# Pacing of the source-row gathers on the gpsimd queue in the second edge pass (`edges1`)

A Trainium2 kernel in raw Bass, reviewed for correctness before it was run.

## The reference

~~~python
import numpy as np
import jax
import jax.numpy as jnp
def _softmax(x, axis=-1):
    return jax.nn.softmax(x, axis=axis)
def _gelu(x):
    return jax.nn.gelu(x, approximate=True)
def _silu(x):
    return jax.nn.silu(x)
def _sigmoid(x):
    return jax.nn.sigmoid(x)
def _layernorm(x, axis=-1, eps=1e-05):
    m = jnp.mean(x, axis=axis, keepdims=True)
    v = jnp.var(x, axis=axis, keepdims=True)
    return (x - m) / jnp.sqrt(v + eps)
def _scatter_add(tgt, idx, src, axis=0):
    return tgt.at[idx].add(src)
def _segment_sum(src, seg, n):
    return jax.ops.segment_sum(src, seg, n)
kernel_name = 'mk_gnn_resnorm_d2_gnn_r8_7307f8'
def setup_inputs(seed: int=0):
    np.random.seed(seed)
    _w = jnp.asarray
    def _rec_inputs():
        import jax
        import jax.numpy as jnp
        _gk = jax.random.key(seed)
        x = -0.0005121 + 1.001 * jax.random.normal(jax.random.fold_in(_gk, 1), (12500, 160), jnp.float32)
        src = jax.random.randint(jax.random.fold_in(_gk, 2), (200000,), 0, 12500, jnp.int32)
        dst = jnp.minimum((12500 * jax.random.uniform(jax.random.fold_in(_gk, 3), (200000,)) ** 2.0).astype(jnp.int32), 99999)
        _o = jnp.argsort(dst, stable=True)
        src = src[_o]
        dst = dst[_o]
        edge_attr_16 = jax.random.uniform(jax.random.fold_in(_gk, 12), (200000, 16), jnp.float32, 0.0, 1)
        edge_attr_4 = 0.000898722 + 1.00012 * jax.random.normal(jax.random.fold_in(_gk, 13), (200000, 4), jnp.float32)
        node_vec1 = jax.random.uniform(jax.random.fold_in(_gk, 15), (12500, 1), jnp.float32, 0.0, 1)
        return (x, src, dst, edge_attr_16, edge_attr_4, node_vec1)
    x, src, dst, edge_attr_16, edge_attr_4, node_vec1 = _rec_inputs()
    def _L0_gnn_setup():
        import jax, jax.numpy as jnp
        import numpy as np
        N, E = (2500, 40000)
        CS, CV = (64, 32)
        AS_, AV, H = (16, 8, 4)
        NB = 16
        SQRT3 = 1.7320508075688772
        SQRT2 = 1.4142135623730951
        EPS = 1e-05
        def _cg_tp(s, v, y0, y1, w_ss, w_sv, w_vs, w_vv0, w_vv1):
            out_s = jnp.concatenate([w_ss * s * y0[:, None], w_vv0 * (jnp.einsum('eci,ei->ec', v, y1) / SQRT3)], axis=-1)
            out_v = jnp.concatenate([(w_sv * s)[:, :, None] * y1[:, None, :], (w_vs * jnp.ones_like(v[..., 0]))[..., None] * v * y0[:, None, None], (w_vv1 * jnp.ones_like(v[..., 0]))[..., None] * (jnp.cross(v, y1[:, None, :]) / SQRT2)], axis=1)
            return (out_s, out_v)
        def _equiv_layernorm(s, v, gamma_s, beta_s, gamma_v):
            mu = jnp.mean(s, axis=-1, keepdims=True)
            var = jnp.var(s, axis=-1, keepdims=True)
            s_n = (s - mu) * jax.lax.rsqrt(var + EPS) * gamma_s + beta_s
            rms = jnp.sqrt(jnp.mean(jnp.sum(v * v, axis=-1), axis=-1, keepdims=True) + EPS)
            v_n = v / rms[..., None] * gamma_v[None, :, None]
            return (s_n, v_n)
        key = jax.random.key(seed)
        ks = jax.random.split(key, 26)
        def rn(k, shape, fan):
            return jax.random.normal(k, shape, jnp.float32) / np.sqrt(fan)
        D1S, D1V = (CS + CV, CS + 2 * CV)
        WN = 2 * CS + 3 * CV
        inp = {'node': jax.random.normal(ks[0], (N, CS + 3 * CV), jnp.float32), 'edge_index': jax.random.randint(ks[1], (2, E), 0, N, jnp.int64 if jax.config.jax_enable_x64 else jnp.int32), 'rbf': jax.random.uniform(ks[2], (E, NB), jnp.float32), 'rsh': jax.random.normal(ks[3], (E, 4), jnp.float32), 'gamma_s': jnp.ones((CS,), jnp.float32), 'beta_s': jnp.zeros((CS,), jnp.float32), 'gamma_v': jnp.ones((CV,), jnp.float32), 'Ws_src': rn(ks[4], (CS, CS), CS), 'Wv_src': rn(ks[5], (CV, CV), CV), 'Ws_dst': rn(ks[6], (CS, CS), CS), 'Wv_dst': rn(ks[7], (CV, CV), CV), 'W_rbf': rn(ks[8], (NB, WN), NB), 'W_alpha': rn(ks[9], (D1S, H * AS_), D1S), 'alpha_dot': rn(ks[10], (1, H, AS_), AS_), 'Ws_val': rn(ks[11], (D1S, CS), D1S), 'Wv_val': rn(ks[12], (D1V, CV), D1V), 'Wg': rn(ks[13], (CS, CV), CS), 'w2_ss': rn(ks[14], (CS,), 1), 'w2_sv': rn(ks[15], (CS,), 1), 'w2_vs': rn(ks[16], (CV,), 1), 'w2_vv0': rn(ks[17], (CV,), 1), 'w2_vv1': rn(ks[18], (CV,), 1), 'Ws_vlin': rn(ks[19], (D1S, H * AS_), D1S), 'Wv_vlin': rn(ks[20], (D1V, H * AV), D1V), 'Wps': rn(ks[21], (H * AS_, CS), H * AS_), 'Wpv': rn(ks[22], (H * AV, CV), H * AV)}
        return inp
    _L0_gnn_all = _L0_gnn_setup()
    _L0_gnn_in = {k: v for k, v in _L0_gnn_all.items() if k in ('gamma_s', 'beta_s', 'gamma_v', 'Ws_src', 'Wv_src', 'Ws_dst', 'Wv_dst', 'W_rbf', 'W_alpha', 'alpha_dot', 'Ws_val', 'Wv_val', 'Wg', 'w2_ss', 'w2_sv', 'w2_vs', 'w2_vv0', 'w2_vv1', 'Ws_vlin', 'Wv_vlin', 'Wps', 'Wpv')}
    del _L0_gnn_all
    def _L1_gnn_setup():
        import jax, jax.numpy as jnp
        import numpy as np
        N = 2500
        E = 40000
        MUL0 = 64
        MUL1 = 32
        FC_IN = 16
        FC_H = 64
        WNUM = 192
        key = jax.random.key(seed)
        ks = jax.random.split(key, 16)
        return {'x': jax.random.normal(ks[0], (N, MUL0 + 3 * MUL1), jnp.float32), 'node_attr': jnp.ones((N, 1), jnp.float32), 'edge_scalars': jax.random.normal(ks[1], (E, FC_IN), jnp.float32), 'edge_attr_sh': jax.random.normal(ks[2], (E, 4), jnp.float32), 'edge_src': jax.random.randint(ks[3], (E,), 0, N), 'edge_dst': jax.random.randint(ks[4], (E,), 0, N), 'Wfc1': jax.random.normal(ks[5], (FC_IN, FC_H), jnp.float32), 'Wfc2': jax.random.normal(ks[6], (FC_H, WNUM), jnp.float32), 'Wsc0': jax.random.normal(ks[7], (MUL0, MUL0), jnp.float32), 'Wsc1': jax.random.normal(ks[8], (MUL1, MUL1), jnp.float32), 'Wl1_0': jax.random.normal(ks[9], (MUL0, MUL0), jnp.float32), 'Wl1_1': jax.random.normal(ks[10], (MUL1, MUL1), jnp.float32), 'Wl2_s': jax.random.normal(ks[11], (MUL0 + MUL1, MUL0), jnp.float32), 'Wl2_v': jax.random.normal(ks[12], (MUL0 + MUL1, MUL1), jnp.float32), 'Wa': 0.1 * jax.random.normal(ks[13], (MUL0 + MUL1, 1), jnp.float32)}
    _L1_gnn_all = _L1_gnn_setup()
    _L1_gnn_in = {k: v for k, v in _L1_gnn_all.items() if k in ('Wfc1', 'Wfc2', 'Wsc0', 'Wsc1', 'Wl1_0', 'Wl1_1', 'Wl2_s', 'Wl2_v', 'Wa')}
    del _L1_gnn_all
    return {'x': x, 'src': src, 'dst': dst, 'edge_attr_16': edge_attr_16, 'edge_attr_4': edge_attr_4, 'node_vec1': node_vec1, 'L0_gnn_gamma_s': _L0_gnn_in['gamma_s'], 'L0_gnn_beta_s': _L0_gnn_in['beta_s'], 'L0_gnn_gamma_v': _L0_gnn_in['gamma_v'], 'L0_gnn_Ws_src': _L0_gnn_in['Ws_src'], 'L0_gnn_Wv_src': _L0_gnn_in['Wv_src'], 'L0_gnn_Ws_dst': _L0_gnn_in['Ws_dst'], 'L0_gnn_Wv_dst': _L0_gnn_in['Wv_dst'], 'L0_gnn_W_rbf': _L0_gnn_in['W_rbf'], 'L0_gnn_W_alpha': _L0_gnn_in['W_alpha'], 'L0_gnn_alpha_dot': _L0_gnn_in['alpha_dot'], 'L0_gnn_Ws_val': _L0_gnn_in['Ws_val'], 'L0_gnn_Wv_val': _L0_gnn_in['Wv_val'], 'L0_gnn_Wg': _L0_gnn_in['Wg'], 'L0_gnn_w2_ss': _L0_gnn_in['w2_ss'], 'L0_gnn_w2_sv': _L0_gnn_in['w2_sv'], 'L0_gnn_w2_vs': _L0_gnn_in['w2_vs'], 'L0_gnn_w2_vv0': _L0_gnn_in['w2_vv0'], 'L0_gnn_w2_vv1': _L0_gnn_in['w2_vv1'], 'L0_gnn_Ws_vlin': _L0_gnn_in['Ws_vlin'], 'L0_gnn_Wv_vlin': _L0_gnn_in['Wv_vlin'], 'L0_gnn_Wps': _L0_gnn_in['Wps'], 'L0_gnn_Wpv': _L0_gnn_in['Wpv'], 'L1_gnn_Wfc1': _L1_gnn_in['Wfc1'], 'L1_gnn_Wfc2': _L1_gnn_in['Wfc2'], 'L1_gnn_Wsc0': _L1_gnn_in['Wsc0'], 'L1_gnn_Wsc1': _L1_gnn_in['Wsc1'], 'L1_gnn_Wl1_0': _L1_gnn_in['Wl1_0'], 'L1_gnn_Wl1_1': _L1_gnn_in['Wl1_1'], 'L1_gnn_Wl2_s': _L1_gnn_in['Wl2_s'], 'L1_gnn_Wl2_v': _L1_gnn_in['Wl2_v'], 'L1_gnn_Wa': _L1_gnn_in['Wa']}
def reference(x, src, dst, edge_attr_16, edge_attr_4, node_vec1, L0_gnn_gamma_s, L0_gnn_beta_s, L0_gnn_gamma_v, L0_gnn_Ws_src, L0_gnn_Wv_src, L0_gnn_Ws_dst, L0_gnn_Wv_dst, L0_gnn_W_rbf, L0_gnn_W_alpha, L0_gnn_alpha_dot, L0_gnn_Ws_val, L0_gnn_Wv_val, L0_gnn_Wg, L0_gnn_w2_ss, L0_gnn_w2_sv, L0_gnn_w2_vs, L0_gnn_w2_vv0, L0_gnn_w2_vv1, L0_gnn_Ws_vlin, L0_gnn_Wv_vlin, L0_gnn_Wps, L0_gnn_Wpv, L1_gnn_Wfc1, L1_gnn_Wfc2, L1_gnn_Wsc0, L1_gnn_Wsc1, L1_gnn_Wl1_0, L1_gnn_Wl1_1, L1_gnn_Wl2_s, L1_gnn_Wl2_v, L1_gnn_Wa):
    import jax
    import jax.numpy as jnp
    def _L0_gnn_ref(node, rbf, rsh, gamma_s, beta_s, gamma_v, Ws_src, Wv_src, Ws_dst, Wv_dst, W_rbf, W_alpha, alpha_dot, Ws_val, Wv_val, Wg, w2_ss, w2_sv, w2_vs, w2_vv0, w2_vv1, Ws_vlin, Wv_vlin, Wps, Wpv, edge_index):
        import jax, jax.numpy as jnp
        import numpy as np
        N, E = (2500, 40000)
        CS, CV = (64, 32)
        AS_, AV, H = (16, 8, 4)
        NB = 16
        SQRT3 = 1.7320508075688772
        SQRT2 = 1.4142135623730951
        EPS = 1e-05
        def _cg_tp(s, v, y0, y1, w_ss, w_sv, w_vs, w_vv0, w_vv1):
            out_s = jnp.concatenate([w_ss * s * y0[:, None], w_vv0 * (jnp.einsum('eci,ei->ec', v, y1) / SQRT3)], axis=-1)
            out_v = jnp.concatenate([(w_sv * s)[:, :, None] * y1[:, None, :], (w_vs * jnp.ones_like(v[..., 0]))[..., None] * v * y0[:, None, None], (w_vv1 * jnp.ones_like(v[..., 0]))[..., None] * (jnp.cross(v, y1[:, None, :]) / SQRT2)], axis=1)
            return (out_s, out_v)
        def _equiv_layernorm(s, v, gamma_s, beta_s, gamma_v):
            mu = jnp.mean(s, axis=-1, keepdims=True)
            var = jnp.var(s, axis=-1, keepdims=True)
            s_n = (s - mu) * jax.lax.rsqrt(var + EPS) * gamma_s + beta_s
            rms = jnp.sqrt(jnp.mean(jnp.sum(v * v, axis=-1), axis=-1, keepdims=True) + EPS)
            v_n = v / rms[..., None] * gamma_v[None, :, None]
            return (s_n, v_n)
        n = node.shape[0]
        e = rsh.shape[0]
        s = node[:, :CS]
        v = node[:, CS:].reshape(n, CV, 3)
        s_n, v_n = _equiv_layernorm(s, v, gamma_s, beta_s, gamma_v)
        src, dst = (edge_index[0], edge_index[1])
        msg_s = (s_n @ Ws_src)[src] + (s_n @ Ws_dst)[dst]
        msg_v = jnp.einsum('ncx,cd->ndx', v_n, Wv_src)[src] + jnp.einsum('ncx,cd->ndx', v_n, Wv_dst)[dst]
        y0, y1 = (rsh[:, 0], rsh[:, 1:4])
        w1 = rbf @ W_rbf
        m1_s, m1_v = _cg_tp(msg_s, msg_v, y0, y1, w1[:, :CS], w1[:, CS:2 * CS], w1[:, 2 * CS:2 * CS + CV], w1[:, 2 * CS + CV:2 * CS + 2 * CV], w1[:, 2 * CS + 2 * CV:])
        a = (m1_s @ W_alpha).reshape(e, H, AS_)
        a = jnp.where(a > 0, a, 0.2 * a)
        a = jnp.sum(a * alpha_dot, axis=-1, keepdims=True)
        amax = jax.ops.segment_max(a, dst, num_segments=n)
        amax = jnp.where(jnp.isfinite(amax), amax, 0.0)
        ex = jnp.exp(a - amax[dst])
        den = jax.ops.segment_sum(ex, dst, num_segments=n)
        alpha = ex / (den[dst] + 1e-16)
        val_s = m1_s @ Ws_val
        val_v = jnp.einsum('ecx,cd->edx', m1_v, Wv_val)
        val_v = val_v * jax.nn.sigmoid(val_s @ Wg)[..., None]
        val_s = jax.nn.sigmoid(val_s)
        m2_s, m2_v = _cg_tp(val_s, val_v, y0, y1, w2_ss, w2_sv, w2_vs, w2_vv0, w2_vv1)
        hs = (m2_s @ Ws_vlin).reshape(e, H, AS_)
        hv = jnp.einsum('ecx,cd->edx', m2_v, Wv_vlin).reshape(e, H, AV, 3)
        h = jnp.concatenate([hs, hv.reshape(e, H, AV * 3)], axis=-1)
        agg = jax.ops.segment_sum(alpha * h, dst, num_segments=n)
        agg_s = agg[:, :, :AS_].reshape(n, H * AS_)
        agg_v = agg[:, :, AS_:].reshape(n, H * AV, 3)
        out = node + jnp.concatenate([agg_s @ Wps, jnp.einsum('ncx,cd->ndx', agg_v, Wpv).reshape(n, CV * 3)], axis=-1)
        return out
    def _L1_gnn_ref(x, node_attr, edge_scalars, edge_attr_sh, edge_src, edge_dst, Wfc1, Wfc2, Wsc0, Wsc1, Wl1_0, Wl1_1, Wl2_s, Wl2_v, Wa):
        import jax, jax.numpy as jnp
        import numpy as np
        N = 2500
        E = 40000
        MUL0 = 64
        MUL1 = 32
        FC_IN = 16
        FC_H = 64
        WNUM = 192
        n = x.shape[0]
        x0 = x[:, :MUL0]
        x1 = x[:, MUL0:].reshape(n, MUL1, 3)
        a = node_attr
        h = jax.nn.silu(edge_scalars @ (Wfc1 / jnp.sqrt(jnp.float32(FC_IN))))
        w = h @ (Wfc2 / jnp.sqrt(jnp.float32(FC_H)))
        w0 = w[:, :64]
        w1 = w[:, 64:128]
        w2 = w[:, 128:160]
        w3 = w[:, 160:192]
        inv8 = 1.0 / jnp.sqrt(jnp.float32(MUL0))
        inv32 = 1.0 / jnp.sqrt(jnp.float32(MUL1))
        sc = jnp.concatenate([x0 @ Wsc0 * a * inv8, (jnp.einsum('num,uv->nvm', x1, Wsc1) * a[..., None] * inv32).reshape(n, 3 * MUL1)], axis=1)
        f0 = x0 @ Wl1_0 * a * inv8
        f1 = jnp.einsum('num,uv->nvm', x1, Wl1_1) * a[..., None] * inv32
        e0 = f0[edge_src]
        e1 = f1[edge_src]
        sh0 = edge_attr_sh[:, :1]
        sh1 = edge_attr_sh[:, 1:4]
        mid0 = w0 * e0 * sh0
        mid1 = w3 * jnp.einsum('eum,em->eu', e1, sh1) / jnp.sqrt(3.0)
        mid2 = w1[:, :, None] * e0[:, :, None] * sh1[:, None, :]
        mid3 = w2[:, :, None] * e1 * sh0[:, :, None]
        cnt = jnp.clip(jax.ops.segment_sum(jnp.ones(edge_dst.shape, x.dtype), edge_dst, num_segments=n), 1.0)
        def smean(v):
            s = jax.ops.segment_sum(v, edge_dst, num_segments=n)
            return s / cnt.reshape((n,) + (1,) * (v.ndim - 1))
        n0, n1 = (smean(mid0), smean(mid1))
        n2, n3 = (smean(mid2), smean(mid3))
        scal = jnp.concatenate([n0, n1], axis=1)
        vec = jnp.concatenate([n2, n3], axis=1)
        inv96 = 1.0 / jnp.sqrt(jnp.float32(MUL0 + MUL1))
        alpha = scal @ Wa * a * inv96
        out_s = scal @ Wl2_s * a * inv96
        out_v = jnp.einsum('num,uv->nvm', vec, Wl2_v) * a[..., None] * inv96
        conv = jnp.concatenate([out_s, out_v.reshape(n, 3 * MUL1)], axis=1)
        return sc + alpha * conv
    edge_index = jnp.stack([src, dst])
    x = _layernorm(x + _L0_gnn_ref(x, edge_attr_16, edge_attr_4, L0_gnn_gamma_s, L0_gnn_beta_s, L0_gnn_gamma_v, L0_gnn_Ws_src, L0_gnn_Wv_src, L0_gnn_Ws_dst, L0_gnn_Wv_dst, L0_gnn_W_rbf, L0_gnn_W_alpha, L0_gnn_alpha_dot, L0_gnn_Ws_val, L0_gnn_Wv_val, L0_gnn_Wg, L0_gnn_w2_ss, L0_gnn_w2_sv, L0_gnn_w2_vs, L0_gnn_w2_vv0, L0_gnn_w2_vv1, L0_gnn_Ws_vlin, L0_gnn_Wv_vlin, L0_gnn_Wps, L0_gnn_Wpv, edge_index), axis=-1)
    x = _layernorm(x + _L1_gnn_ref(x, node_vec1, edge_attr_16, edge_attr_4, src, dst, L1_gnn_Wfc1, L1_gnn_Wfc2, L1_gnn_Wsc0, L1_gnn_Wsc1, L1_gnn_Wl1_0, L1_gnn_Wl1_1, L1_gnn_Wl2_s, L1_gnn_Wl2_v, L1_gnn_Wa), axis=-1)
    return x
_drawn_inputs = setup_inputs
def setup_inputs(seed=0):
    import zlib
    import numpy as np
    out = dict(_drawn_inputs(seed))
    spreads = {'L0_gnn_gamma_s': (1.0, 0.6), 'L0_gnn_beta_s': (0.0, 0.8), 'L0_gnn_gamma_v': (1.0, 0.6)}
    factors = {'L0_gnn_w2_vv1': 2.671,
     'L1_gnn_Wfc1': 8.0,
     'L1_gnn_Wfc2': 8.0,
     'L1_gnn_Wl1_0': 8.0,
     'L1_gnn_Wl1_1': 8.0,
     'L1_gnn_Wl2_s': 8.0,
     'L1_gnn_Wl2_v': 8.0,
     'L1_gnn_Wa': 8.0,
     'L1_gnn_Wsc0': 5.012,
     'L1_gnn_Wsc1': 4.271}
    for name, (base, spread) in spreads.items():
        noise = np.random.default_rng([zlib.crc32(name.encode()), seed]).standard_normal(out[name].shape)
        drawn = base * np.exp(spread * noise) if base else spread * noise
        out[name] = jnp.asarray(drawn.astype(out[name].dtype))
    for name, factor in factors.items():
        out[name] = (out[name] * factor).astype(out[name].dtype)
    return out
~~~

## The kernel before

This version passed the check below.

Parts that the change does not touch are left out, as marked.

~~~python
import math
from contextlib import ExitStack
import numpy as np
import concourse.bass as bass
from concourse import mybir
P = 128
TILES = 4
GROUP = TILES * P
RING = 4
CS, CV = 64, 32
D = CS + 3 * CV
HEADS, AS, AV = 4, 16, 8
HW = AS + 3 * AV
HROW = HEADS * (HW + 1)
WN = 2 * CS + 3 * CV
WE = 192
SPARE = 2 * RING
SEG_TILES = 16
CHUNK = 7
PAIRS = ((0, 0), (1, 0), (2, 0), (0, 1), (1, 1), (0, 2))
PARTS_OF_PAIRS = (3, 2, 1)
BASIS = 16 * len(PAIRS)
JOINTS = ((0, 4), (4, CHUNK))
ITEMS = CHUNK + len(JOINTS)
MID = CS + CV
ACC1 = 4 * MID
EPS = 1e-5
FAR = 1.0e38
# ... lines 29 to 31 left out
ALU = mybir.AluOpType
ACT = mybir.ActivationFunctionType
AX = mybir.AxisListType.X
ENGINE = mybir.EngineType
# ... lines 36 to 59 left out
def constants(nc, ident, iota):
    with ExitStack() as ctx:
        made = ctx.enter_context(nc.semaphore("const_made"))
        iota_i = ctx.enter_context(nc.sbuf_tensor("iota_i", [P, P], I32))
# ... lines 64 to 72 left out
def staircase(nc, ctx, name, first_dst, units, blocks, unit_row, slot_row, b128, keep, until_row, block_row, ident, banks, room):
# ... lines 74 to 78 left out
    def sb(n, shape, dt=F32):
        return ctx.enter_context(nc.sbuf_tensor(f"{name}_{n}", shape, dt))
# ... lines 81 to 95 left out
    loaded = ctx.enter_context(nc.semaphore(f"{name}_loaded"))
    patterns = ctx.enter_context(nc.semaphore(f"{name}_patterns"))
    done = ctx.enter_context(nc.semaphore(f"{name}_dve"))
    summed = ctx.enter_context(nc.semaphore(f"{name}_summed"))
# ... lines 100 to 194 left out
def prepare(nc, rbf_d, basis_d, xn, table_src, table_dst, w, ident, issued):
# ... lines 196 to 202 left out
    with ExitStack() as ctx:
        def sb(n, shape, dt=F32):
            return ctx.enter_context(nc.sbuf_tensor(f"t_{n}", shape, dt))
        def sem(n):
            return ctx.enter_context(nc.semaphore(f"t_{n}"))
# ... lines 208 to 221 left out
        pt = [ctx.enter_context(nc.psum_tensor(f"t_pt{i}", [P, 512], F32)) for i in range(2)]
        po = [ctx.enter_context(nc.psum_tensor(f"t_po{i}", [P, 512], F32)) for i in range(2)]
# ... lines 224 to 229 left out
        NORMED = 17
        SPREADS = 9
        ROOT_AT = 4
        LAST_PART_AT, WHOLE_AT, MIDDLE_PART_AT = 1, 2, 5
# ... lines 234 to 246 left out
        def copied(n):
            return 1 if isinstance(n, int) and n == 0 else n * 2
        def moved(n):
            return n * 2 + (3 if not isinstance(n, int) or n < items - 1 else 2)
# ... lines 251 to 254 left out
        def _(sp):
# ... lines 256 to 266 left out
            def store(c, r):
                if isinstance(c, int) and c < 0:
                    return
                sp.wait_ge(taken, moved(c * ITEMS + ITEMS - 1))
                sp.dma_start(sv[c], o[:, r, :, 0:D]).then_inc(stored[r], 16)
                sp.dma_start(dv[c], o[:, r, :, D:2 * D]).then_inc(stored[r], 16)
            def store_parts(c, r, at):
                if isinstance(c, int) and c < 0:
                    return
                sp.wait_ge(rounded, c * 3 + 3)
# ... lines 277 to 416 left out
def edges(nc, walk, idx_d, y_d, rbf_d, table_src, table_dst, h_d, w, ident, logits, issued, dst_windows, dst_i, windows_in):
    groups = idx_d.shape[0]
    T = TILES
    HD = HEADS * AS
    with ExitStack() as ctx:
        def sb(n, shape, dt=F32):
            return ctx.enter_context(nc.sbuf_tensor(f"e_{n}", shape, dt))
        def psum(n, size=512):
            return ctx.enter_context(nc.psum_tensor(f"e_{n}", [P, size], F32))
        def sem(n):
            return ctx.enter_context(nc.semaphore(f"e_{n}"))
# ... lines 428 to 472 left out
        LIN, VS = CV, CV + HEADS
        VX = VS + CV
# ... lines 475 to 477 left out
        HS = 3 * CV
        HA, HL = HS + HD, HS + HD + CV
        weights, zeroed, scaled, setup, ones_set = (sem("weights"), sem("zeroed"), sem("scaled"), sem("setup"),
                                                    sem("ones_set"))
        idx_in, y_in, rbf_in, gathered = ([sem(f"{n}{r}") for r in range(RING)]
                                          for n in ("idx_in", "y_in", "rbf_in", "gathered"))
        stored = [sem(f"stored{r}") for r in range(2)]
        parted, stacked = sem("parted"), sem("stacked")
# ... lines 486 to 500 left out
        FIRST, SECOND, THIRD = 14, 9, 2
# ... lines 502 to 507 left out
        def turn(u, second_tp, k):
            if second_tp:
                return u * 6 + ((5 if isinstance(u, int) and u == groups - 1 else 9) + k)
            return k + 1 if isinstance(u, int) and u == 0 else u * 6 + (k - 1)
        def rounds(engine, body):
            for r in range(RING):
# ... lines 514 to 552 left out
        def _(sp):
# ... lines 554 to 561 left out
            def load(u, r, i):
                at = u * GROUP if isinstance(u, int) else sp.snap(u * GROUP)
                if not isinstance(u, int) or u >= RING:
                    wait(sp, gathered[r], i * 32 * T)
                    sp.dma_start(idx[:, r, :], idx_d[u]).then_inc(idx_in[r], 16)
                wait(sp, radial, u - (RING - 1))
# ... lines 568 to 571 left out
        def _(pool):
# ... lines 573 to 575 left out
            def gather(u, r, i):
# ... lines 577 to 581 left out
                for side, (table, into) in enumerate(((table_src, g_src), (table_dst, g_dst))):
                    if side == 1 and (not isinstance(u, int) or u >= RING):
                        wait(pool, gated, u - RING)
                        pool.sem_inc(issued, 1)
                    for t in range(T):
                        c = side * T + t
                        pool.indirect_dma_start(
                            out=into[:, r, t, :], out_offset=None, in_=table,
                            in_offset=bass.IndirectOffsetOnAxis(ap=idx[:, r, c:c + 1], axis=0),
                        ).then_inc(gathered[r], 16)
            def body(u, r, i):
                gather(u + 3, (r + 3) % RING, i + (r + 3) // RING)
# ... lines 594 to 781 left out
        def _(dve):
# ... lines 783 to 812 left out
            def message(u, r, i):
                dve.wait_ge(gathered[r], (i + 1) * 32 * T)
                wait(dve, first, u * FIRST)
                message_of_tile(r, 0)
# ... lines 817 to 949 left out
def softmax(nc, dst_i, windows_in, logits, ident, sums):
# ... lines 951 to 953 left out
    with ExitStack() as ctx:
        def sb(n, shape, dt=F32):
            return ctx.enter_context(nc.sbuf_tensor(f"s_{n}", shape, dt))
        def sem(n):
            return ctx.enter_context(nc.semaphore(f"s_{n}"))
# ... lines 959 to 967 left out
        IN = 4
        ps_in = [ctx.enter_context(nc.psum_tensor(f"s_in{i}", [P, 512], F32)) for i in range(IN)]
        ps_out = [ctx.enter_context(nc.psum_tensor(f"s_out{i}", [P, 512], F32)) for i in range(2)]
        ps_c = ctx.enter_context(nc.psum_tensor("s_c", [P, 512], F32))
# ... lines 972 to 977 left out
        AHEAD_SCANNED, BEFORE_MARKED, BEFORE_CARRIED = 3 + HEADS, 6 + HEADS, 12 + HEADS
        AFTER_MARKED, AFTER_CARRIED = 15 + 2 * HEADS, 19 + 2 * HEADS
        CENTRED = [AFTER_CARRIED + n for n in (4, 6, 9, 12)]
# ... lines 981 to 1111 left out
def reduce_values(nc, h_d, unit_row, b128, until_row, block_row, dst_tiles, weights_of_edges, sums, blocks, iota):
    steps = b128.shape[1]
    groups = h_d.shape[0]
    T = TILES
    PAIR = 2
    UNITS = PAIR * RING
    with ExitStack() as ctx:
        def sb(n, shape, dt=F32):
            return ctx.enter_context(nc.sbuf_tensor(f"r_{n}", shape, dt))
        def sem(n):
            return ctx.enter_context(nc.semaphore(f"r_{n}"))
# ... lines 1123 to 1127 left out
        ps = [ctx.enter_context(nc.psum_tensor(f"r_ps{i}", [P, 512], F32)) for i in range(RING)]
        count_ps = ctx.enter_context(nc.psum_tensor("r_count_ps", [P, 512], F32))
# ... lines 1130 to 1132 left out
        EARLY = 2
# ... lines 1134 to 1269 left out
def middle(nc, xn, sums, factor_d, table, resid_d, idx_d, sources, sources_in, w, w1, ident, issued):
    chunks = xn.shape[0] // P // CHUNK
    with ExitStack() as ctx:
        def sb(n, shape, dt=F32):
            return ctx.enter_context(nc.sbuf_tensor(f"m_{n}", shape, dt))
        def sem(n):
            return ctx.enter_context(nc.semaphore(f"m_{n}"))
# ... lines 1277 to 1289 left out
        pt = [ctx.enter_context(nc.psum_tensor(f"m_pt{i}", [P, 512], F32)) for i in range(2)]
        po = [ctx.enter_context(nc.psum_tensor(f"m_po{i}", [P, 512], F32)) for i in range(2)]
# ... lines 1292 to 1295 left out
        AVERAGE, NORM, COMPLETE = 7, 4 + 4 * CHUNK, 3
        SPREAD = 3 + 2 * CHUNK
        ROOT_AT, FIRST_ROOT_AT, LAST_ROOT_AT = 2, 4, 5
# ... lines 1299 to 1313 left out
        def base(c):
            return c * ITEMS if isinstance(c, int) and c < 2 else (c - 1) * (2 * ITEMS)
        def rows_base(c):
            if isinstance(c, int) and c >= chunks - 2:
                return (chunks - 1) * 2 * ITEMS + (c - (chunks - 2)) * ITEMS
            return (c + 1) * (2 * ITEMS) + ITEMS
        def copied(n):
            return 1 if isinstance(n, int) and n == 0 else n * 2
        def moved(n):
            return n * 2 + (3 if not isinstance(n, int) or n < chunks * ITEMS * 2 - 1 else 2)
# ... lines 1324 to 1356 left out
        def _(act):
# ... lines 1358 to 1376 left out
            def averages(c, r):
                def move(k, bank):
# ... lines 1379 to 1383 left out
                    return nc.scalar.activation(proj[:, r, first:end, P:D],
                                                bank[:, 0:lanes_of(k)].rearrange("p (b f) -> p b f", f=CV), ACT.Copy)
                first_one = isinstance(c, int) and c == 1
                items(base(c), r if isinstance(c, int) and c < 2 else 0, move,
                       FIRST_ROOT_AT if first_one else None, 0)
            def rows(c, r, j, parity, root_at, of, last=False):
# ... lines 1390 to 1414 left out
        def _(pe):
# ... lines 1416 to 1446 left out
            def averages(c, r, turn_next):
                items(base(c), r if isinstance(c, int) and c < 2 else 0,
                      lambda k, slot: turn_average(c, r, k, slot), turn_next, wp_a, wp_b, 1)
            def rows(c, r, parity, turn_next):
# ... lines 1451 to 1485 left out
                    into = part.rearrange("p b (h k) -> p b k h", h=HEADS)
                    from_sums = of_sums[:, :, lo * HEADS:(lo + size) * HEADS].rearrange("p b (k h) -> p b k h", h=HEADS)
                    d.up(nc.vector.tensor_tensor(into, from_sums, bc(den[:], 2, size), ALU.mult))
                assert d.n == AVERAGE
            def normalise(c, r, j, between):
                if not within(c):
                    return
                d = Count(normed, c, NORM)
                dve.wait_ge(taken, moved(base(c) + ITEMS - 1))
                dve.wait_ge(x_in[r], (j + 1) * 16)
                dve.wait_ge(averaged, (c + 1) * AVERAGE)
                wait(dve, normed, c * NORM)
                wait(dve, completed, (c - 1) * COMPLETE)
                d.up(nc.vector.tensor_copy(count[1][:, r], count[0][:, r]))
                dve.wait_ge(normed, d.up(nc.vector.scalar_tensor_tensor(z[:], x[:, r], 2.0, proj[:, r], ALU.mult,
                                                                        ALU.add)))
                norm_steps(nc, dve, issued, d, z, tuples, moments, stat, root, rinv, rooted, c,
                           ((x1[:, r], 0, P), (x1_last[:, r], P, D)), between)
                assert d.n == NORM
            def complete(c, r):
                if not within(c):
                    return
                d = Count(completed, c, COMPLETE)
                dve.wait_ge(taken, moved(rows_base(c) + ITEMS - 1))
                dve.wait_ge(normed, (c + 1) * NORM)
                d.up(nc.vector.tensor_tensor(rest[:, r, :, 0:P], x1[:, r], o[:, r, :, D:D + P], ALU.add))
                d.up(nc.vector.tensor_tensor(rest[:, r, :, P:D], x1_last[:, r], o[:, r, :, D + P:2 * D], ALU.add))
                d.up(nc.vector.tensor_copy(rest[:, r, :, D], count[1][:, r]))
                assert d.n == COMPLETE
            def body(c, r, j):
                def next_average():
                    average(c + 1, 1 - r, j + r)
                if within(c - 1):
                    normalise(c - 1, 1 - r, j - 1 + r, next_average)
                else:
                    next_average()
                complete(c - 2, r)
            average(0, 0, 0)
            in_pairs_between(dve, chunks, body)
            normalise(chunks - 1, 1, chunks // 2 - 1, lambda: None)
            complete(chunks - 2, 0)
            complete(chunks - 1, 1)
def edges1(nc, idx_d, y_d, rbf_d, table, unit_row, slot_row, b128, keep, until_row, sources, sources_in, w1, iota, room, sums_d, issued):
    steps = b128.shape[1]
    groups = idx_d.shape[0]
    T = TILES
    HALF = GROUP // 2
    AHEAD = 2
    PARTS = 8
    UNITS = PARTS * RING
    with ExitStack() as ctx:
        def sb(n, shape, dt=F32):
            return ctx.enter_context(nc.sbuf_tensor(f"f_{n}", shape, dt))
        def sem(n):
            return ctx.enter_context(nc.semaphore(f"f_{n}"))
        def ring_sem(n, size):
            return [sem(f"{n}{r}") for r in range(size)]
        free = room[:].rearrange("p a b -> p (a b)")
        def of_room(at, *shape):
            part = free[:, at:at + math.prod(shape)]
            names = "xyz"[:len(shape)]
            return part.rearrange(f"p ({' '.join(names)}) -> p {' '.join(names)}", **dict(zip(names, shape)))
        W0, W2, W1, W3 = 0, CS, CS + CV, 2 * CS + CV
        turn_row = sb("turn_row", [1, steps], I32)
        unit_back = sb("unit_back", [1, steps], I32)
        slot_back = sb("slot_back", [1, steps], I32)
        until_back = sb("until_back", list(until_row.shape), I32)
        turned_round = sem("turned_round")
        w_1, rest_1, w_2 = sb("w_1", [16, CS]), sb("rest_1", [16, CS]), sb("w_2", [P, WE])
        parts_1, stack_1 = sb("parts_1", [16, 3, CS], BF16), sb("stack_1", [BASIS, CS], BF16)
        src, dst = sb("src", [P, PARTS, RING * T], I32), sb("dst", [P, RING, T], I32)
        y, rbf = sb("y", [P, RING, T, 6]), sb("rbf", [BASIS, RING, GROUP], BF16)
        rows_of_units = sb("e", [P, UNITS * T, D])
        hidden = sb("hidden", [P, 2, HALF])
        ey = sb("ey", [P, T, 3, CV])
        dot = sb("dot", [P, T, CV])
        we = sb("we", [P, T, CS])
        q = of_room(0, RING, T, ACC1)
        rel = sb("rel", [P, 2, T])
        apart = of_room(RING * T * (ACC1 + P), 2, T, P)
        onehot = of_room(RING * T * ACC1, RING, T, P)
        b128_back = of_room(RING * T * (ACC1 + P) + 2 * T * P + RING * ACC1, steps)
        keep_back = of_room(RING * T * (ACC1 + P) + 2 * T * P + RING * ACC1 + steps, steps)
        acc = of_room(RING * T * (ACC1 + P) + 2 * T * P, RING, ACC1)
        ps_h = [ctx.enter_context(nc.psum_tensor(f"f_ps_h{i}", [P, 512], F32)) for i in range(2)]
        ps_w = [ctx.enter_context(nc.psum_tensor(f"f_ps_w{i}", [P, 1024], F32)) for i in range(2)]
        of_tiles = [ps[:].rearrange("p (t k) -> p t k", t=T) for ps in ps_w]
        y_of_tiles = [ps[:, :, WE:WE + 3] for ps in of_tiles]
        ps_a = [ctx.enter_context(nc.psum_tensor(f"f_ps_a{i}", [P, 512], F32)) for i in range(2)]
        weights, scaled, parted, stacked = sem("weights"), sem("scaled"), sem("parted"), sem("stacked")
        attrs_in, rbf_in, stored = (ring_sem(n, RING) for n in ("attrs_in", "rbf_in", "stored"))
        gathered = ring_sem("gathered", RING)
        hid, silu, radial, weighted, product, hot, multiplied, added, copied, landed = (
            sem(n) for n in ("hid", "silu", "radial", "weighted", "product", "hot", "multiplied", "added", "copied",
                             "landed"))
        near = sem("near")
        PRODUCT = 8
        def rounds(engine, body, size=steps):
            for r in range(RING):
                body(r, r, 0)
            last = size // RING - 1
            with engine.Fori(1, last) as i:
                for r in range(RING):
                    body(i * RING + r, r, i)
            for r in range(RING):
                body(last * RING + r, r, last)
        def numbered_rounds(engine, load, body, size=steps):
            given = load(0)
            for r in range(RING):
                body(r, r, 0, given[r])
            last = size // RING - 1
            with engine.Fori(1, last) as i:
                given = load(i * RING)
                for r in range(RING):
                    body(i * RING + r, r, i, given[r])
            given = load(last * RING)
            for r in range(RING):
                body(last * RING + r, r, last, given[r])
        def present(s):
            return not isinstance(s, int) or 0 <= s < steps
        def ahead(r, i, by):
            return (r + by) % RING, i + (r + by) // RING
        block = ctx.enter_context(nc.Block())
        @block.sync
        def _(sp):
            sp.dma_start(w_1[:], w1["Wfc1"]).then_inc(weights, 16)
            for half in range(2):
                into = w_2[half * CS:(half + 1) * CS]
                for at, source, n in ((W0, 0, CS), (W2, 2 * CS, CV), (W1, CS, CS), (W3, 2 * CS + CV, CV)):
                    sp.dma_start(into[:, at:at + n], w1["Wfc2"][:, source:source + n]).then_inc(weights, 16)
            sp.wait_ge(parted, 5)
            stack_weight(sp, parts_1, stack_1, stacked)
            sp.wait_ge(turned_round, 6)
            def units(s):
                return numbers(nc, ENGINE.SP, unit_back, s, groups - 1)
            def body(s, r, i, unit):
                at = sp.snap(unit * GROUP)
                wait(sp, hid, s - (RING - 1))
                load_basis(sp, rbf[:, r, :], rbf_d, at, rbf_in[r])
                wait(sp, weighted, s - (RING - 1))
                sp.dma_start(y[:, r], y_d[unit]).then_inc(attrs_in[r], 16)
                wait(sp, near, (s - (RING - 1)) * 2)
                sp.dma_start(dst[:, r, :], idx_d[unit][:, T:2 * T]).then_inc(attrs_in[r], 16)
            numbered_rounds(sp, units, body)
        @block.gpsimd
        def _(pool):
            pool.wait_ge(sources_in, 16)
            def tell(r, part):
                pool.wait_ge(gathered[r], (part + 1) * 16 * T)
                pool.sem_inc(landed, 1)
            def copy(u, place):
                nc.gpsimd.tensor_copy(src[:, place, :],
                                      sources[:, bass.ds((groups - RING - u) * T, RING * T)]).then_inc(copied, 1)
            def fetch(part, place, first, last=False):
                u = part * RING
                pool.wait_ge(copied, part + 1)
                pool.sem_inc(issued, 1)
                for r in range(RING):
                    if not first:
                        until = pool.value_load(until_back[0:1, bass.ds(u - UNITS + r, 1)], min_val=1, max_val=steps)
                        pool.wait_ge(product, until * PRODUCT)
                        pool.sem_inc(issued, 1)
                    before = part if r else part - 1
                    started = r > 0 or not first or place > 0
                    if started:
                        tell((r - 1) % RING, before)
                    for t in range(T):
                        at = (RING - 1 - r) * T + t
                        pool.indirect_dma_start(
                            out=rows_of_units[:, (place * RING + r) * T + t, :], out_offset=None, in_=table,
                            in_offset=bass.IndirectOffsetOnAxis(ap=src[:, place, at:at + 1], axis=0),
                        ).then_inc(gathered[r], 16)
                    if r == 1 and not last:
                        copy(u + RING, (place + 1) % PARTS)
            parts = groups // RING
            turns = parts // PARTS
            copy(0, 0)
            for place in range(PARTS):
                fetch(place, place, True)
            pool.wait_ge(turned_round, 6)
            with pool.Fori(1, turns) as turn:
                for place in range(PARTS):
                    fetch(turn * PARTS + place, place, False)
            for part in range(turns * PARTS, parts):
                fetch(part, part % PARTS, False, part == parts - 1)
            tell(RING - 1, parts - 1)
        @block.tensor
        def _(pe):
            pe.wait_ge(scaled, 1)
            pe.wait_ge(stacked, 16 * len(PAIRS))
            def hidden_layer(s, r, i):
                if not present(s):
                    return
                pe.wait_ge(rbf_in[r], (i + 1) * 16 * len(PARTS_OF_PAIRS))
                wait(pe, silu, s - 1)
                for half in range(2):
                    last = nc.tensor.matmul(ps_h[r % 2][half * CS:(half + 1) * CS, 0:HALF], stack_1[:],
                                            rbf[:, r, half * HALF:(half + 1) * HALF], start=True, stop=True)
                last.then_inc(hid, 1)
            def radial_weights(s, r, i):
                if not present(s):
                    return
                pe.wait_ge(silu, s + 1)
                wait(pe, product, (s - 1) * PRODUCT)
                for n in range(T // 2):
                    for half in range(2):
                        t = half * 2 + n
                        rows = slice(half * CS, (half + 1) * CS)
                        last = nc.tensor.matmul(ps_w[r % 2][:, t * 256:t * 256 + WE],
                                                hidden[rows, r % 2, n * P:(n + 1) * P], w_2[rows, :],
                                                start=True, stop=True)
                last.then_inc(radial, 1)
            def sums(s, r, i):
                slot = r % 2
                pe.wait_ge(hot, s + 1)
                wait(pe, added, s - 1)
                pe.wait_ge(product, (s + 1) * PRODUCT)
                for t in range(T):
                    last = nc.tensor.matmul(ps_a[slot][:, 0:ACC1], onehot[:, r, t, :], q[:, r, t, :],
                                            start=t == 0, stop=t == T - 1)
                last.then_inc(multiplied, 1)
            def body(s, r, i):
                hidden_layer(s + AHEAD + 1, *ahead(r, i, AHEAD + 1))
                radial_weights(s + AHEAD, *ahead(r, i, AHEAD))
                sums(s, r, i)
            hidden_layer(0, 0, 0)
            for s in range(AHEAD):
                hidden_layer(s + 1, (s + 1) % RING, (s + 1) // RING)
                radial_weights(s, s, 0)
            rounds(pe, body)
        @block.scalar
        def _(act):
            def activate(s, r, i):
                if not present(s):
                    return
                act.wait_ge(hid, s + 1)
                wait(act, radial, s - 1)
                nc.scalar.activation(hidden[:, r % 2, :], ps_h[r % 2][:, 0:HALF], ACT.Silu,
                                     scale=1.0 / math.sqrt(16.0)).then_inc(silu, 1)
            def take_weights(s, r, i):
                if not present(s):
                    return
                act.wait_ge(attrs_in[r], (i + 1) * 32)
                act.wait_ge(radial, s + 1)
                nc.scalar.activation(y_of_tiles[r % 2], y[:, r, :, 1:4], ACT.Copy)
                for t in range(T):
                    of_tile = of_tiles[r % 2][:, t, 0:MID]
                    last = nc.scalar.activation(of_tile, of_tile, ACT.Copy, scale=y[:, r, t, 0:1])
                last.then_inc(weighted, 1)
            def hots(s, r, i):
                if not present(s):
                    return
                act.wait_ge(attrs_in[r], (i + 1) * 32)
                wait(act, hot, s - 1)
                nc.scalar.activation(rel[:, r % 2, :], dst[:, r, :], ACT.Identity, bias=b128_back[:, bass.ds(s, 1)],
                                     scale=-1.0).then_inc(near, 1)
                act.wait_ge(near, s * 2 + 1)
                for t in range(T):
                    last = nc.scalar.activation(apart[:, r % 2, t, :], iota[:], ACT.Abs,
                                                bias=rel[:, r % 2, t:t + 1])
                last.then_inc(near, 1)
                wait(act, multiplied, s - (RING - 1))
                act.wait_ge(near, s * 2 + 2)
                nc.scalar.activation(onehot[:, r], apart[:, r % 2], ACT.Relu, bias=1.0, scale=-1.0).then_inc(hot, 1)
            def slots(s):
                if isinstance(s, int) and s < RING:
                    return [None] * RING
                return numbers(nc, ENGINE.Activation, slot_back, s - RING, sums_d.shape[0] - 1)
            def store(s, r, slot):
                if not present(s):
                    return
                act.wait_ge(added, s + 1)
                act.dma_start(sums_d[slot], acc[:, r, :]).then_inc(stored[r], 16)
            def body(s, r, i, slot):
                activate(s + AHEAD + 1, *ahead(r, i, AHEAD + 1))
                take_weights(s + AHEAD, *ahead(r, i, AHEAD))
                hots(s + 2, *ahead(r, i, 2))
                store(s - RING, r, slot)
            act.wait_ge(turned_round, 6)
            activate(0, 0, 0)
            for s in range(AHEAD):
                activate(s + 1, (s + 1) % RING, 0)
                take_weights(s, s, 0)
            for s in range(2):
                hots(s, s, 0)
            numbered_rounds(act, slots, body)
            last_slots = numbers(nc, ENGINE.Activation, slot_back, steps - RING, sums_d.shape[0] - 1)
            for r in range(RING):
                store(steps - RING + r, r, last_slots[r])
            for r in range(RING):
                act.wait_ge(stored[r], 16 * (steps // RING))
        @block.vector
        def _(dve):
            round_ = lambda instruction: instruction.then_inc(turned_round, 1)
            round_(nc.vector.tensor_copy(unit_back[:], unit_row[:, ::-1]))
            round_(nc.vector.tensor_scalar(turn_row[:], unit_row[:, ::-1], -1.0, float(groups - 1), ALU.mult, ALU.add))
            round_(nc.vector.tensor_copy(b128_back[:], b128[:, ::-1]))
            round_(nc.vector.tensor_copy(slot_back[:], slot_row[:, ::-1]))
            round_(nc.vector.tensor_copy(keep_back[:, 1:steps], keep[:, :0:-1]))
            round_(nc.vector.tensor_scalar(until_back[:, 0:groups - 1], until_row[:, groups - 2::-1], -1.0, float(steps),
                                           ALU.mult, ALU.add))
            dve.wait_ge(turned_round, 6)
            dve.wait_ge(weights, 16 * 9)
            nc.vector.tensor_scalar(w_2[:, 0:W3], w_2[:, 0:W3], 1.0 / math.sqrt(CS), None, ALU.mult)
            nc.vector.tensor_scalar(w_2[:, W3:WE], w_2[:, W3:WE], 1.0 / math.sqrt(3.0 * CS), None,
                                    ALU.mult).then_inc(scaled, 1)
            split_weight(nc, dve, w_1[:], rest_1[:], parts_1, parted)
            mult = lambda out, a, b: nc.vector.tensor_tensor(out, a, b, ALU.mult)
            plus = lambda out, a, b: nc.vector.tensor_tensor(out, a, b, ALU.add)
            def products(s, r, i, between):
                d = Count(product, s, PRODUCT)
                w = of_tiles[r % 2]
                turn = dve.value_load(turn_row[0:1, bass.ds(s, 1)], min_val=0, max_val=groups - 1)
                slot = dve.snap((turn % UNITS) * T)
                e0 = rows_of_units[:, bass.ds(slot, T), 0:CS]
                e1 = rows_of_units[:, bass.ds(slot, T), CS:D].rearrange("p t (x c) -> p t x c", x=3)
                yx = y_of_tiles[r % 2]
                vectors = q[:, r, :, MID:ACC1].rearrange("p t (x c) -> p t x c", x=3)
                dve.wait_ge(landed, turn + 1)
                dve.wait_ge(weighted, s + 1)
                wait(dve, product, s * PRODUCT)
                k_ey = d.up(mult(ey[:], e1, bc(yx, 3, CV)))
                k_we = d.up(mult(we[:], w[:, :, W1:W1 + CS], e0))
                dve.wait_ge(product, k_ey)
                k_dot = d.up(plus(dot[:], ey[:, :, 0, :], ey[:, :, 1, :]))
                wait(dve, multiplied, s - (RING - 1))
                dve.wait_ge(product, k_we)
                d.up(mult(vectors[:, :, :, 0:CS], bc(we[:], 2, 3), bc(yx, 3, CS)))
                d.up(mult(q[:, r, :, 0:CS], w[:, :, 0:CS], e0))
                dve.wait_ge(product, k_dot)
                k_dot = d.up(plus(dot[:], dot[:], ey[:, :, 2, :]))
                d.up(mult(vectors[:, :, :, CS:MID], bc(w[:, :, W2:W2 + CV], 2, 3), e1))
                between()
                dve.wait_ge(product, k_dot)
                d.up(mult(q[:, r, :, CS:MID], w[:, :, W3:W3 + CV], dot[:]))
                assert d.n == PRODUCT
            def add(s, r, i):
                if not present(s):
# ... lines 1824 to 1827 left out
                wait(dve, added, s)
                if isinstance(s, int) and s == 0:
                    nc.vector.tensor_copy(acc[:, 0, :], ps_a[0][:, 0:ACC1]).then_inc(added, 1)
                else:
# ... lines 1832 to 1839 left out
def final(nc, sums_d, factor_d, resid_d, out, w1, ident, issued):
    blocks = resid_d.shape[0] // P
    chunks = blocks // CHUNK
    PARTS = ACC1 // P
    with ExitStack() as ctx:
        def sb(n, shape, dt=F32):
            return ctx.enter_context(nc.sbuf_tensor(f"l_{n}", shape, dt))
        def sem(n):
            return ctx.enter_context(nc.semaphore(f"l_{n}"))
# ... lines 1849 to 1858 left out
        pt = [ctx.enter_context(nc.psum_tensor(f"l_pt{i}", [P, 512], F32)) for i in range(2)]
        po = [ctx.enter_context(nc.psum_tensor(f"l_po{i}", [P, 512], F32)) for i in range(2)]
# ... lines 1861 to 1863 left out
        ADDED = 1 + CHUNK
        SPREAD = ADDED + 2 * CHUNK + 1
        SHARE, FINISH = 3, SPREAD + 1 + CHUNK
        ROOT_AT = 5
# ... lines 1868 to 1871 left out
        def copied(n):
            return 1 if isinstance(n, int) and n == 0 else n * 2
        def moved(n):
            return n * 2 + (3 if not isinstance(n, int) or n < blocks - 1 else 2)
# ... lines 1876 to 2001 left out
def message_passing(nc, xn, idx, harmonics, rbf, dst_windows, dst_tiles, first_dst, factor, w, w1, out):
# ... lines 2003 to 2005 left out
    def dram(name, shape):
        return nc.dram_tensor(name, shape, F32, kind="Internal").ap()
# ... lines 2008 to 2011 left out
    basis = nc.dram_tensor("basis", [48, rbf.shape[1]], BF16, kind="Internal").ap()
    with ExitStack() as ctx:
        ident = ctx.enter_context(nc.sbuf_tensor("ident", [P, P], F32))
        iota = ctx.enter_context(nc.sbuf_tensor("iota", [P, P], F32))
        issued = ctx.enter_context(nc.semaphore("issued"))
# ... lines 2017 to 2019 left out
        rows = (ctx.enter_context(nc.sbuf_tensor("unit_row", [1, steps], I32)),
                ctx.enter_context(nc.sbuf_tensor("slot_row", [1, steps], I32)),
                ctx.enter_context(nc.sbuf_tensor("b128", [P, steps], F32)),
                ctx.enter_context(nc.sbuf_tensor("keep", [P, steps], F32)))
        until_row = ctx.enter_context(nc.sbuf_tensor("until_row", [1, first_dst.shape[1] * P], I32))
        block_row = ctx.enter_context(nc.sbuf_tensor("block_row", [1, steps + RING], I32))
        walk = (first_dst, groups, blocks, *rows, until_row, block_row)
        unit_row, slot_row, b128, keep = rows
        sums0 = ctx.enter_context(nc.sbuf_tensor("sums0", [P, blocks + RING, HROW + 1], F32))
        with ExitStack() as inner:
            logits = inner.enter_context(nc.sbuf_tensor("logits", [P, tiles, HEADS], F32))
            dst_i = inner.enter_context(nc.sbuf_tensor("dst_i", list(dst_windows.shape), I32))
            windows_in = inner.enter_context(nc.semaphore("windows_in"))
# ... lines 2033 to 2036 left out
        sources = ctx.enter_context(nc.sbuf_tensor("sources", [P, tiles], I32))
        sources_in = ctx.enter_context(nc.semaphore("sources_in"))
# ... lines 2039 to 2076 left out
def kernel(**inputs):
# ... lines 2078 to 2084 left out
    def given(name, a):
        a = np.ascontiguousarray(a)
        arrays[name] = a
        return nc.dram_tensor(name, a.shape, _mybir.dt.from_np(a.dtype), kind="ExternalInput").ap()
# ... lines 2089 to 2091 left out
    out = nc.dram_tensor("out", laid[0].shape, _mybir.dt.from_np(np.dtype("float32")), kind="ExternalOutput").ap()
# ... lines 2093 to 2097 left out
~~~

## The change

The gpsimd stream of `edges1` gathers source rows unit by unit, and used to wait until one unit had landed completely before starting the next. The new version waits until three quarters of the previous unit's count has arrived, starts the first gather of the next unit, and only then waits for the full count and increments `landed`. This keeps the DMA queue supplied across the boundary between units. Consumers are still told about a unit only after its full count.

~~~diff
--- before.py
+++ after.py
@@ -1647,15 +1647,17 @@
                         pool.sem_inc(issued, 1)
                     before = part if r else part - 1
                     started = r > 0 or not first or place > 0
                     if started:
-                        tell((r - 1) % RING, before)
+                        pool.wait_ge(gathered[(r - 1) % RING], before * 16 * T + 16 * (T - 1))
                     for t in range(T):
                         at = (RING - 1 - r) * T + t
                         pool.indirect_dma_start(
                             out=rows_of_units[:, (place * RING + r) * T + t, :], out_offset=None, in_=table,
                             in_offset=bass.IndirectOffsetOnAxis(ap=src[:, place, at:at + 1], axis=0),
                         ).then_inc(gathered[r], 16)
+                        if t == 0 and started:
+                            tell((r - 1) % RING, before)
                     if r == 1 and not last:
                         copy(u + RING, (place + 1) % PARTS)
             parts = groups // RING
             turns = parts // PARTS
~~~

## The check

The check is the build for the chip, then a run in the instruction-level simulator with its race detector on. The run must end, and the outputs must be finite and agree with the reference within bounds. The ways it can end:

A. it passes
B. a data race: two accesses to the same memory (SBUF, PSUM or DRAM) that nothing orders, a PSUM bank conflict among them
C. a semaphore race: a wait that different increments can meet, or an increment or clear that is not ordered with a wait and can change what the wait sees
D. deadlock or hang: instructions wait on each other for ever, whether the build finds the cycle, the simulator stops, or the run times out
E. NaN or inf turns up in an output or on the way
F. wrong values: finite, but they differ from the reference by more than the check allows
G. a read of memory that was never written or still holds another tile's data, or an access out of bounds
H. the build refuses the kernel: no space, an operand or instruction that the hardware rules do not allow, or a check of the builder such as low-precision accumulation
I. the chip stops the program with an error

## The review, before the run

**Semaphore `gathered[r]`: the place that deserves the least trust.** Each unit issues T = 4 indirect DMAs, and each adds 16 to `gathered[r]`. `tell` waits for `(part + 1) * 16 * T`, the sum of everything issued on that semaphore so far. Only one set of increments can meet that wait.

The new line is `pool.wait_ge(gathered[(r - 1) % RING], before * 16 * T + 16 * (T - 1))`. Take part 0, r = 1, so `before` is 0 and the wait is `gathered[0] >= 48`. Four gathers with 64 increments between them have been issued on `gathered[0]`, and nothing has waited on any of them separately.

Gathers 0, 1 and 2 can meet 48, but so can 0, 1 and 3, or 1, 2 and 3. Twelve engine increments from each of the four would do it as well. The same holds in every later trip: earlier parts contribute exactly `before * 64`, and the remaining 48 come from four unordered DMAs.

The Trainium skill's page "DMA: Bandwidth & Descriptors" says that a DMA's engines finish independently. It also says that two DMAs in flight on one semaphore can fill each other's count. Sharing the Pool queue therefore does not make the value 48 mean "the first three". Every other DMA wait shown here takes a full total: `attrs_in[r]` at `(i + 1) * 32`, `weights` at `16 * 9`, and `gathered[r]` at `(i + 1) * 32 * T` in `edges`. This is the first wait on a partial sum. A detector that asks which increments met a wait should object at the first such wait, r = 1 of part 0.

**Does data depend on the ambiguous wait?** No. It only paces the queue. The first gather's destination is released by `pool.wait_ge(product, until * PRODUCT)`, which still precedes it. Its indices are covered by `pool.wait_ge(copied, part + 1)`. Wrong values are unlikely even if the wait passes early.

**`rows_of_units` and `landed`.** `tell((r - 1) % RING, before)` still waits for the full 64 per unit before `pool.sem_inc(landed, 1)`. The vector engine still waits `landed >= turn + 1`. Moving `tell` after the t = 0 gather is harmless, because that gather writes another unit's slot. Safe.

**Counts.** `started` is false only for r = 0, place 0 of the first pass. Each later unit runs `tell` exactly once, at t = 0, and `tell(RING - 1, parts - 1)` closes the last one. The number of `landed` increments is unchanged. Safe.

**Deadlock.** The wait for 48 follows all four gathers that supply it. `landed` for the previous unit was already announced after the `product` wait of the current unit, so no new cycle arises. Each gather's start needs no later event. Safe.

**Reuse of `src`.** `copy(u + RING, (place + 1) % PARTS)` writes a place last read seven parts earlier, and those units have all been told. Safe.

**Queue depth.** At most five gathers are outstanding, the previous four plus one. `edges` already issues eight per unit and runs up to three units ahead. Safe.

**Build.** The operands are unchanged. `before` may be a register expression, as it was inside `tell`. Elsewhere on this queue a wait ahead of an indirect DMA is followed by a `sem_inc`; here the DMA follows directly. No line shown makes that illegal, so a small chance remains.

**Numerics, bounds, uninitialised reads, PSUM.** No address, shape, PSUM bank or arithmetic changes.

What remains for a pass is a detector that treats DMAs from one queue as completing in order, so that 48 has a single meaning. The documented completion rule speaks against that.

Chances: A 24%, B 4%, C 63%, D 3%, E 0.5%, F 1%, G 1%, H 3%, I 0.5%.

Forecast: C.

## The result

The version failed with a semaphore race.

~~~text
SemaphoreRace: Pool (I-8509) waits for semaphore $216 f_gathered0 >= 48, which can be met by Pool (I-8497) (incremented it to 16), Pool (I-8500) (incremented it to 32), Pool (I-8503) (incremented it to 48) and also by Pool (I-8500) (incremented it to 32), Pool (I-8503) (incremented it to 48), Pool (I-8506) (incremented it to 64): on hardware the wait may pass after either.
~~~

## The repair

A later version passed the same check. Against the failing version:

~~~diff
--- before.py
+++ after.py
@@ -1568,19 +1568,19 @@
         keep_back = of_room(RING * T * (ACC1 + P) + 2 * T * P + RING * ACC1 + steps, steps)
         acc = of_room(RING * T * (ACC1 + P) + 2 * T * P, RING, ACC1)
         ps_h = [ctx.enter_context(nc.psum_tensor(f"f_ps_h{i}", [P, 512], F32)) for i in range(2)]
         ps_w = [ctx.enter_context(nc.psum_tensor(f"f_ps_w{i}", [P, 1024], F32)) for i in range(2)]
         of_tiles = [ps[:].rearrange("p (t k) -> p t k", t=T) for ps in ps_w]
         y_of_tiles = [ps[:, :, WE:WE + 3] for ps in of_tiles]
         ps_a = [ctx.enter_context(nc.psum_tensor(f"f_ps_a{i}", [P, 512], F32)) for i in range(2)]
         weights, scaled, parted, stacked = sem("weights"), sem("scaled"), sem("parted"), sem("stacked")
         attrs_in, rbf_in, stored = (ring_sem(n, RING) for n in ("attrs_in", "rbf_in", "stored"))
-        gathered = ring_sem("gathered", RING)
+        gathered, fourth = ring_sem("gathered", RING), ring_sem("fourth", RING)
         hid, silu, radial, weighted, product, hot, multiplied, added, copied, landed = (
             sem(n) for n in ("hid", "silu", "radial", "weighted", "product", "hot", "multiplied", "added", "copied",
                              "landed"))
         near = sem("near")
         PRODUCT = 8
         def rounds(engine, body, size=steps):
             for r in range(RING):
                 body(r, r, 0)
             last = size // RING - 1
@@ -1625,42 +1625,44 @@
                 wait(sp, weighted, s - (RING - 1))
                 sp.dma_start(y[:, r], y_d[unit]).then_inc(attrs_in[r], 16)
                 wait(sp, near, (s - (RING - 1)) * 2)
                 sp.dma_start(dst[:, r, :], idx_d[unit][:, T:2 * T]).then_inc(attrs_in[r], 16)
             numbered_rounds(sp, units, body)
         @block.gpsimd
         def _(pool):
             pool.wait_ge(sources_in, 16)
             def tell(r, part):
-                pool.wait_ge(gathered[r], (part + 1) * 16 * T)
+                pool.wait_ge(gathered[r], (part + 1) * 16 * (T - 1))
+                pool.wait_ge(fourth[r], (part + 1) * 16)
                 pool.sem_inc(landed, 1)
             def copy(u, place):
                 nc.gpsimd.tensor_copy(src[:, place, :],
                                       sources[:, bass.ds((groups - RING - u) * T, RING * T)]).then_inc(copied, 1)
             def fetch(part, place, first, last=False):
                 u = part * RING
                 pool.wait_ge(copied, part + 1)
                 pool.sem_inc(issued, 1)
                 for r in range(RING):
                     if not first:
                         until = pool.value_load(until_back[0:1, bass.ds(u - UNITS + r, 1)], min_val=1, max_val=steps)
                         pool.wait_ge(product, until * PRODUCT)
                         pool.sem_inc(issued, 1)
                     before = part if r else part - 1
                     started = r > 0 or not first or place > 0
                     if started:
-                        pool.wait_ge(gathered[(r - 1) % RING], before * 16 * T + 16 * (T - 1))
+                        pool.wait_ge(gathered[(r - 1) % RING], (before + 1) * 16 * (T - 1))
+                        pool.sem_inc(issued, 1)
                     for t in range(T):
                         at = (RING - 1 - r) * T + t
                         pool.indirect_dma_start(
                             out=rows_of_units[:, (place * RING + r) * T + t, :], out_offset=None, in_=table,
                             in_offset=bass.IndirectOffsetOnAxis(ap=src[:, place, at:at + 1], axis=0),
-                        ).then_inc(gathered[r], 16)
+                        ).then_inc(fourth[r] if t == T - 1 else gathered[r], 16)
                         if t == 0 and started:
                             tell((r - 1) % RING, before)
                     if r == 1 and not last:
                         copy(u + RING, (place + 1) % PARTS)
             parts = groups // RING
             turns = parts // PARTS
             copy(0, 0)
             for place in range(PARTS):
                 fetch(place, place, True)
~~~

## Which parts matter

Each of these was run through the same check:

- only the part of the repair at lines 1577 to 1577 (from `gathered = ring_sem("gathered", RING)`) of the failing version: failed with a semaphore race, as before
- only the part of the repair at lines 1651 to 1651 (from `pool.wait_ge(gathered[(r - 1) % RING], before * 16 * T + 16 * (T - 1))`) of the failing version: failed with a semaphore race, as before
- the repair without its part at lines 1634 to 1634 (from `pool.wait_ge(gathered[r], (part + 1) * 16 * T)`) of the failing version: deadlocked ("DeadlockException: Deadlock detected! / simulate(): machine quiescent with 26 timeline(s) still parked — deadlock: /   core 0 I-10630: parked on DeviceAcquire { device: Engine { engine: PE, component: WAIT_STAGE }, role: OTHER, parts: DeviceParts { mask: 65535, mode: 0 } }")
- the repair without its part at lines 1651 to 1651 (from `pool.wait_ge(gathered[(r - 1) % RING], before * 16 * T + 16 * (T - 1))`) of the failing version: deadlocked ("DeadlockException: Deadlock detected! / simulate(): machine quiescent with 26 timeline(s) still parked — deadlock: /   core 0 I-10740: parked on DeviceAcquire { device: Engine { engine: PE, component: WAIT_STAGE }, role: OTHER, parts: DeviceParts { mask: 65535, mode: 0 } }")
- the repair without its part at lines 1657 to 1657 (from `).then_inc(gathered[r], 16)`) of the failing version: failed with a semaphore race, as before

## Why

**The fault.** The cause is the new wait `pool.wait_ge(gathered[(r - 1) % RING], before * 16 * T + 16 * (T - 1))`, together with the line that feeds it, `.then_inc(gathered[r], 16)`. All T = 4 gathers of a unit add 16 to the same semaphore, 64 in all. The wait asks for only 48 of the new 64.

**How the message arises.** A threshold of 48 on `f_gathered0` needs `before` = 0 and `(r - 1) % RING` = 0. That is r = 1 of part 0. By then Pool has issued the four gathers of r = 0, and no wait has separated them. The tool names four increments, to 16, 32, 48 and 64.

The first three, I-8497, I-8500 and I-8503, meet the wait. So do the last three, I-8500, I-8503 and I-8506. The value 48 therefore names no particular three gathers. The earlier `tell` asked for `(part + 1) * 16 * T`, which is everything issued so far on that semaphore, and that version passed.

**What removes it.** The repair gives the last gather of each unit its own semaphore, with `).then_inc(fourth[r] if t == T - 1 else gathered[r], 16)`. `gathered[r]` now receives 48 per part. The pacing wait `(before + 1) * 16 * (T - 1)` is then again the whole total issued on it. The next gathers on that semaphore come only after the `tell` that closes the unit. The wait now means the first three gathers, so its meaning is repaired and the check is not merely silenced.

**What each part does, by the runs.**
- Declaring `fourth` alone still races, because nothing uses it.
- The new pacing line alone still races. Its first threshold is again 48, with 64 arriving.
- The repair without the split `then_inc` still races, for the same reason. The split is essential.
- The repair without the new `tell` deadlocks. In code order the four gathers of r = 0 come first, then the first gather of r = 1, then `tell(0, 0)`. The next gathers on `gathered[0]` come only in part 1. The old `tell` waits for 64 while only 48 have been issued, and Pool itself must get past that wait to issue more.
- The repair without the new pacing line also deadlocks. The old formula passes while `before` is 0. At part 1, r = 1 it asks `gathered[0]` for 64 + 48 = 112, while two parts give 96. The next gathers on `gathered[0]` stand in part 2, behind that wait.

Both deadlock messages name a parked PE instruction. The counts above place the cause on Pool, and the printed text does not show the chain between them.

So the split removes the ambiguity. The new thresholds in the pacing wait and in `tell` keep the counts consistent with it, and the declaration only supplies the names.

**Not settled.** The added `pool.sem_inc(issued, 1)` was only removed together with the new threshold, and that run's deadlock follows from the threshold alone. It changes no count on `gathered`. Whether the repair passes without it is not run.

## On a chip

On a chip the wait could pass after different gathers, or after part of each, because the Trainium skill's "DMA: Bandwidth & Descriptors" says engines finish independently and an intermediate value does not tell which bytes have landed. By the code only the pacing would vary: `tell` still waits for all 64 before it raises `landed`, and the next gather writes another unit's slot. No wrong data is expected from this wait; no chip run is shown.

## The review in hindsight

The review named the fault and the letter. The deciding step was to put numbers into the new wait: "Take part 0, r = 1, so `before` is 0 and the wait is `gathered[0] >= 48`". It then listed which of the four gathers could supply 48, and two of its sets, gathers 0, 1, 2 and gathers 1, 2, 3, match the two sets in the tool's message. It also compared the new wait with other DMA waits shown, and the three it named take a full total.

It kept two questions apart: whether the value 48 has one meaning, and whether any data depends on it. It answered no to both and still forecast a semaphore race, which is what the detector reports.

It noted that the new wait goes straight to an indirect DMA without a `sem_inc`, and gave that only a small chance of mattering. The repair adds one there, but no run isolates it. No real flaw shows in its argument.

## What to carry to other kernels

When a wait on a DMA semaphore is lowered from the full total to a fraction, count the DMAs issued on it since the last full wait; if more than the threshold needs can contribute, the wait has several meanings, even when all come from one queue. To wait for some DMAs of a batch, give the remaining ones their own semaphore. Then recompute every threshold on both semaphores over successive trips, because here either threshold left at its old form deadlocked.
